# A change to a kernel

A Trainium2 kernel in Tile. Each change is traced through the code before it is run; then its result is given, and at the end why.

## The inputs

From the reference program:

~~~python
kernel_name = 'mk_gnn_ffn_d2_gnn_r16_3b7cc6'
~~~

The reference program's inputs, by name, type and shape:

~~~text
x: float32 [6250, 256]
src: int32 [100000]
dst: int32 [100000]
edge_type_16: int32 [100000]
edge_weight1: float32 [100000, 1]
L0_gnn_W: float32 [256, 8, 32]
L0_gnn_att_src: float32 [8, 32]
L0_gnn_att_dst: float32 [8, 32]
L0_gnn_bias: float32 [256]
L0_ffn_router_w: float32 [32, 256]
L0_ffn_router_b: float32 [32]
L0_ffn_W1: float32 [32, 256, 64]
L0_ffn_b1: float32 [32, 64]
L0_ffn_W2: float32 [32, 64, 256]
L0_ffn_b2: float32 [32, 256]
L1_gnn_weight: float32 [16, 256, 256]
L1_ffn_Wr: float32 [256, 8]
L1_ffn_br: float32 [8]
L1_ffn_W1: float32 [8, 256, 512]
L1_ffn_b1: float32 [8, 512]
L1_ffn_W2: float32 [8, 512, 256]
L1_ffn_b2: float32 [8, 256]
L1_ffn_gamma: float32 [256]
L1_ffn_beta: float32 [256]
~~~

## The kernel

This version passes the check below. Parts that the changes do not touch are left out, as marked.

~~~python
import itertools
import math
from contextlib import ExitStack
import concourse.bass as bass
import concourse.tile as tile
from concourse import mybir
from concourse.bass import ds
from concourse.masks import make_identity
from concourse._compat import with_exitstack
F32 = mybir.dt.float32
I32 = mybir.dt.int32
AF = mybir.ActivationFunctionType
# ... lines 13 to 17 left out
PSUM = bass.MemoryType.PSUM
DRAM = bass.MemoryType.DRAM
P = 128
D = 256
KC = D // P
HEADS = 8
# ... lines 24 to 28 left out
Q = 4
# ... lines 30 to 68 left out
):
    nc = tc.nc
    N = x.shape[0]
    NG = src.shape[0]
# ... lines 73 to 75 left out
    HA = D + HEADS
    HW = HA + HEADS
    RING = 16
    CHUNKS = [(0, 6), (6, 22), (22, NT)]
    blocks = [(t, min(4, NT - 1 - t), P) for t in range(0, NT - 1, 4)]
    blocks.append((NT - 1, 1, TAIL))
# ... lines 82 to 86 left out
    dram = ctx.enter_context(tc.tile_pool(name="dram", bufs=1, space=DRAM))
# ... lines 88 to 137 left out
    class Chunk:
        def __init__(self, a, b, x_sort=None):
            self.a, self.b, self.nt = a, b, b - a
            self.xt = (min(N, b * P) - a * P + E1 * (P - 1)) // P
            self.x_sort, self.sorted, self.free, self.taken = x_sort, False, lambda: True, []
            if x_sort is None:
                self.x_sort = dram.tile([self.xt * P, 2 * D], F32, name=f"x_sort{a}_{b}")
            self.y_sort = dram.tile([self.xt * P, D], F32, name=f"y_sort{a}_{b}")
    largest = max(CHUNKS, key=lambda c: min(N, c[1] * P) - c[0] * P)
    chunks = [Chunk(*largest)]
    chunks = [chunks[0] if c == largest else Chunk(*c, x_sort=chunks[0].x_sort) for c in CHUNKS]
# ... lines 149 to 177 left out
        nc.vector.tensor_scalar(o, off, float(P), None, op0=ALU.is_lt)
# ... lines 179 to 183 left out
    with tc.tile_pool(name="prep", bufs=1) as prep, tc.tile_pool(name="prep_p", bufs=1, space=PSUM) as prep_p:
# ... lines 185 to 291 left out
    with tc.tile_pool(name="ga", bufs=2) as pa, tc.tile_pool(name="ga1", bufs=1) as pa1, \
            tc.tile_pool(name="ga_p", bufs=2, space=PSUM) as pp:
# ... lines 294 to 304 left out
        nc.vector.tensor_scalar(wa[:, :, HA:HW], wa[:, :, D:HA], NEG_SLOPE, None, op0=ALU.mult)
        mx = pa1.tile([P, 2 * HEADS], F32, name="mx")
        nc.vector.memset(mx, -3e38)
        for t0, n, r in blocks:
# ... lines 309 to 312 left out
            xT = transpose_block(pp, pa, lambda j: x0[:r, j, :], n, r, 2)
            hb = pa.tile([P, 4, HW], F32, name="hb")
            for j in range(n):
                ph = pp.tile([P, D + 3 * HEADS], F32, name="ph")
# ... lines 317 to 321 left out
                nc.vector.tensor_tensor(mx[:r, :HEADS], ph[:r, D:HA], mx[:r, :HEADS], ALU.max)
                nc.vector.scalar_tensor_tensor(mx[:r, HEADS:], ph[:r, D:HA], -1.0, mx[:r, HEADS:],
                                               op0=ALU.mult, op1=ALU.max)
            node_dma(nc.scalar, hb, H_tab, t0, n, r, True)
        pm = pp.tile([2 * HEADS, P], F32, name="pm", bufs=1)
# ... lines 327 to 329 left out
        pb = bcast_row(pp, pa1, mc, 2 * HEADS, "amax")
# ... lines 331 to 340 left out
    class Group:
# ... lines 342 to 367 left out
        def block(self, ring=False):
            b = self.bk[0:1, 0:1] if self.dynamic else meta[0:1, int(ring), self.g : self.g + 1]
            return nc.values_load(b, engines=(DVE,), min_val=0, max_val=RING - 1 if ring else NT - 1,
# ... lines 371 to 378 left out
        def onehot(self, weighted):
            n = P if self.dynamic else QW
            oh = self.pool.tile([P, T, n], F32, name="oh")
            column = lambda a: a.rearrange("p (t o) -> p t o", o=1).to_broadcast([P, T, n])
            nc.vector.tensor_tensor(oh, iota[:, None, :n].to_broadcast([P, T, n]), column(self.rl), ALU.is_equal)
            if weighted:
                nc.vector.tensor_tensor(oh, oh, column(self.w), ALU.mult)
            return oh
        def load_dst(self):
            n = GE if self.dynamic else QT * P
            self.db = self.pool.tile([P, n], I32, name="db", bufs=1 if self.dynamic else 2)
            if self.dynamic:
                nc.sync.dma_start(self.db, dst_rows[ds(self.g, 1), :].to_broadcast([P, GE]))
                return
            for q in range(Q):
                nc.scalar.dma_start(self.db[q * QW : (q + 1) * QW, :],
                                    bass.AP(tensor=dst.tensor, offset=dst.offset + self.g * GE + q * n,
                                            ap=[[0, QW], [1, n]]))
        def load_terms(self, aw):
            for q in range(Q):
                r = nc.values_load(qlo[0:1, q, self.g : self.g + 1], engines=(SP,), min_val=0, max_val=N - 1,
                                   skip_runtime_bounds_check_because="at most N - 1 by the minimum")
                nc.sync.dma_start(aw[q * QW : (q + 1) * QW, q, :], ad_tab[ds(r, QW), :])
            self.aw = aw
        def onehot_t(self):
            n = T if self.dynamic else QT
            oT = self.pool.tile([P, n, P], F32, name="oT")
            node = self.win(2) if self.dynamic else qnode[:, self.g : self.g + 1]
            nc.scalar.activation(oT, self.db.rearrange("p (t e) -> p t e", t=n), AF.Abs, bias=node, scale=-1.0)
            nc.scalar.activation(oT, oT, AF.Relu, bias=ones[:, 0:1], scale=-1.0)
            return oT
# ... lines 410 to 414 left out
        def quarters(self, psum, oh, vals, width):
            ps = psum.tile([P, 512], F32, name="qagg")
            for u in range(QT):
                for q in range(Q):
                    t = q * QT + u
                    nc.tensor.matmul(ps[q * QW : (q + 1) * QW, :width], lhsT=oh[:, t, :], rhs=vals[:, t, :width],
                                     start=u == 0, stop=u == QT - 1)
            return ps
        def leave(self, ps, width):
            qs = self.pool.tile([P, width], F32, name="qs")
            nc.scalar.copy(qs, ps[:, :width])
            pl = self.pool.tile([P, P], F32, name="pl")
            nc.vector.tensor_scalar(pl, iota, qrow[:, self.g : self.g + 1], None, op0=ALU.is_equal)
            return qs, pl
        def place(self, psum, parts, width):
            qs, pl = parts
            ps = psum.tile([P, 512], F32, name="agg")
            nc.tensor.matmul(ps[:, :width], lhsT=pl, rhs=qs, start=True, stop=True)
            return ps
        def add(self, ps, width, acc, ring=False):
            b = self.block(ring)
            for w in range(2):
                a = acc[:, ds(b + w, 1), :width].rearrange("p o c -> p (o c)")
                nc.vector.scalar_tensor_tensor(a, ps[:, :width], self.win(w), a, op0=ALU.mult, op1=ALU.add)
    def gat_rows(gr):
        return gr.gather(H_tab[:, :], gr.idx0, HW, "hs", 1 if gr.dynamic else 4)
    def gat_dest(gr):
        oT = gr.onehot_t()
        if not gr.dynamic:
            return oT, gr.aw
        b = gr.block()
        aw = gr.pool.tile([P, 2 * HEADS], F32, name="aw")
        nc.vector.tensor_scalar(aw, adsh[:, ds(b, 1), :].rearrange("p o c -> p (o c)"), gr.win(0), None, op0=ALU.mult)
        nc.vector.scalar_tensor_tensor(aw, adsh[:, ds(b + 1, 1), :].rearrange("p o c -> p (o c)"), gr.win(1), aw,
                                       op0=ALU.mult, op1=ALU.add)
        return oT, aw
    def gat_pick(gr, parts, psum):
        oT, aw = parts
        pq = psum.tile([P, 512], F32, name="pe")
        ex = pq[:, T * 2 * HEADS : T * 3 * HEADS].rearrange("p (t h) -> p t h", t=T)
        if gr.dynamic:
            pe = pq[:, : T * 2 * HEADS].rearrange("p (t h) -> p t h", t=T)
            for t in range(T):
                nc.tensor.matmul(pe[:, t, :], lhsT=oT[:, t, :], rhs=aw, start=True, stop=True)
            return pe, ex
        w = Q * 2 * HEADS
        for u in range(QT):
            nc.tensor.matmul(pq[:, u * w : (u + 1) * w], lhsT=oT[:, u, :], rhs=aw.rearrange("p q h -> p (q h)"),
                             start=True, stop=True)
        return pq[:, : QT * w].rearrange("p (u q h) -> p q u h", u=QT, q=Q), ex
    def gat_terms(gr, hs, dest):
        pe, ex = dest
        z = gr.pool.tile([P, T, 2 * HEADS], F32, name="z")
        split = (lambda a: a) if gr.dynamic else (lambda a: a.rearrange("p (q u) h -> p q u h", u=QT))
        nc.vector.tensor_tensor(split(z), split(hs[:, :, D:]), pe, ALU.add)
        dz = gr.pool.tile([P, T, HEADS], F32, name="dz")
        nc.vector.tensor_tensor(dz, z[:, :, :HEADS], z[:, :, HEADS:], ALU.max)
        if gr.dynamic or gr.g == NG - 1:
            nc.vector.tensor_scalar_min(dz, dz, 0.0)
        nc.scalar.activation(ex, dz, AF.Exp)
        nc.scalar.copy(hs[:, :, D:HA], ex)
    def gat_scale(hs, dest):
        hv = hs[:, :, :D].rearrange("p t (h d) -> p t h d", h=HEADS)
        pv = dest[1].rearrange("p t (h o) -> p t h o", o=1)
        nc.vector.tensor_tensor(hv, hv, pv.to_broadcast([P, T, HEADS, HD]), ALU.mult)
    def gat_whole(gr, psum, acc):
        hs = gat_rows(gr)
        gr.load_dst()
        dest = gat_pick(gr, gat_dest(gr), psum)
        gat_terms(gr, hs, dest)
        gat_scale(hs, dest)
        gr.add(gr.mult(psum, gr.onehot(False), hs, HA), HA, acc)
    def rgcn_rows(gr):
        return gr.gather(T_tab.rearrange("n r o -> (n r) o"), gr.idx1, D, "ts", 1 if gr.dynamic else 4)
    def rgcn_whole(gr, psum, acc):
        hs = rgcn_rows(gr)
        gr.add(gr.mult(psum, gr.onehot(True), hs, D), D, acc)
    def group_windows(pool, body):
        with tc.For_i(0, NG, 1) as g:
            gr = Group(pool, g, True)
# ... lines 495 to 504 left out
    def own_max(gr, psum):
        hs = gr.gather(H_tab[:, :], gr.idx0, HW, "hs", 1)
        gr.load_dst()
        oT = gr.onehot_t()
        b = gr.block()
        mk = gr.pool.tile([P, T * P], F32, name="mk")
        nc.vector.tensor_scalar(mk, oT.rearrange("p t e -> p (t e)"), 1.0, BIG, op0=ALU.subtract, op1=ALU.mult)
# ... lines 512 to 527 left out
    with tc.If(flag(1) > 0):
        with tc.tile_pool(name="own", bufs=1) as po, tc.tile_pool(name="own_p", bufs=2, space=PSUM) as pp:
            nc.vector.memset(mt, -BIG)
            group_windows(po, lambda gr: own_max(gr, pp))
    with tc.tile_pool(name="sh", bufs=1) as ph:
# ... lines 533 to 539 left out
        nc.sync.dma_start(ad_tab.rearrange("(b p) h -> p b h", p=P), adsh)
    es_mt.close()
    class Flow:
        def __init__(self, es, bufs, psum_bufs):
            self.open, self.bufs = 0, 1
            self.ready = False
            enter = lambda name, **kw: es.enter_context(tc.tile_pool(name=name, **kw))
            self.c, self.rt = enter("fl_c", bufs=1), enter("fl_r", bufs=bufs)
            self.ex, self.tp = enter("fl_x", bufs=2), enter("fl_t", bufs=2)
            self.pt = enter("fl_pt", bufs=1, space=PSUM)
            self.pb = enter("fl_pb", bufs=psum_bufs, space=PSUM)
            self.wr = self.c.tile([P, KC, NREL, D], F32, name="wr")
            self.gb = self.c.tile([P, D], F32, name="gb")
            self.rwT = self.c.tile([P, KC, E1], F32, name="rwT")
            self.rb = self.c.tile([P, E1], F32, name="rb")
            self.ecol = self.c.tile([P, E1], F32, name="ecol")
            self.before = self.c.tile([P, P], F32, name="before")
            self.hid = [self.c.tile([H1 + 1, 2, P], F32, name=f"hid{i}") for i in range(2)]
        def consts(self, zero):
            yield
            nc.vector.tensor_scalar(self.ecol, iota[:, :E1], float(-E1), None, op0=ALU.add)
            nc.vector.tensor_scalar(self.before, iota[:, :P], pcol[:, 0:1], None, op0=ALU.is_gt)
            for h in self.hid:
                nc.vector.memset(h[H1 : H1 + 1, :, :], 1.0)
            nc.sync.dma_start(self.gb, row_bcast(gat_bias, D))
            nc.sync.dma_start(self.rb, row_bcast(router_b, E1))
            rw = self.rt.tile([E1, D], F32, name="xs2", bufs=4)
            nc.sync.dma_start(rw, router_w)
            zr = self.rt.tile([P, 2 * D], F32, name="xs2", bufs=4)
            nc.vector.memset(zr, 0.0)
            pr = self.pb.tile([P, 512], F32, name="pb")
            for k in range(KC):
                nc.tensor.transpose(pr[:, k * E1 : (k + 1) * E1], rw[:, k * P : (k + 1) * P], ident[:E1, :E1])
            nc.vector.tensor_copy(self.rwT, pr[:, : KC * E1].rearrange("p (k e) -> p k e", k=KC))
            nc.sync.dma_start(w_tab.rearrange("e p w -> p e w"), zr[:, None, : B1C + 4].to_broadcast([P, E1, B1C + 4]))
            for k in range(KC):
                nc.sync.dma_start(w_tab[:, :, k * H1 : (k + 1) * H1], f1_w1[:, k * P : (k + 1) * P, :])
            nc.sync.dma_start(w_tab[:, :H1, W2C:B1C], f1_w2)
            nc.sync.dma_start(w_tab[:, H1, W2C:B1C], f1_b2)
            nc.sync.dma_start(w_tab[:, :H1, B1C], f1_b1)
            yield
            for c in range(zero.shape[0] // P):
                nc.sync.dma_start(zero[c * P : (c + 1) * P, :], zr)
                if c % 4 == 3:
                    yield
            self.ready = True
            for r in range(NREL):
                nc.sync.dma_start(self.wr[:, :, r, :], rel_w[r].rearrange("(k p) o -> p k o", p=P))
                if r % 2 == 1:
                    yield
        def norm(self, pool, get, put, n, r, tag, scalar):
            mv, rs = ln_stats(pool, get, n, r, tag)
            yield
            if scalar:
                nb = pool.tile([P, 4], F32, name="nb" + tag)
                nc.vector.scalar_tensor_tensor(nb[:r, :n], mv[:r, :n, 0], -1.0, rs[:r, :n], op0=ALU.mult, op1=ALU.mult)
            for j in range(n):
                if scalar:
                    nc.scalar.activation(put(j), get(j), AF.Identity, bias=nb[:r, j : j + 1], scale=rs[:r, j : j + 1])
                else:
                    nc.vector.tensor_scalar(put(j), get(j), mv[:r, j, 0:1], rs[:r, j : j + 1],
                                            op0=ALU.subtract, op1=ALU.mult)
        def take(self, ck, sums, ready):
            pool = self.rt
            for t0, n, r in steps_of(ck.a, ck.b, 4):
                while self.open == self.bufs:
                    yield None
                self.open += 1
                xr = pool.tile([P, 4, 2 * D], F32, name="xr", bufs=1)
                node_dma(nc.sync, xr[:, :, :D], x, t0, n, r, False)
                while not ready(t0 + n):
                    yield None
                blk = sums.block(t0, n, r)
                den = pool.tile([P, 4, HEADS], F32, name="den")
                nc.vector.tensor_scalar_max(den[:r, :n, :], blk[:, :, D:], 1e-36)
                nc.vector.reciprocal(den[:r, :n, :], den[:r, :n, :])
                o = xr[:r, :n, D:]
                for j in range(n):
                    nc.vector.tensor_tensor(
                        o[:, j, :].rearrange("p (h d) -> p h d", h=HEADS),
# ... lines 620 to 634 stand in the diff
            run = pool.tile([P, E1], F32, name="run", bufs=nch)
            nc.vector.memset(run, 0.0)
            me = pool.tile([P, ck.nt], F32, name="me", bufs=nch)
            nc.vector.memset(me, float(-E1))
            rsl = pool.tile([P, ck.nt], F32, name="rsl", bufs=nch)
            for i, (t0, n, r) in enumerate(steps_of(ck.a, ck.b, 4)):
                while len(ck.taken) <= i:
                    yield None
                xr = ck.taken[i]
                xT = pool.tile([P, KC, 4 * P], F32, name="xT", bufs=1)
                nn = (n - 1) * P + r
                for k in range(KC):
                    pt = self.pt.tile([P, 512], F32, name="pt") if k == 0 else self.pb.tile([P, 512], F32, name="pb")
# ... lines 648 to 653 stand in the diff
                    for k in range(KC):
                        nc.tensor.matmul(pl[:r, j * E1 : (j + 1) * E1], lhsT=xT[:, k, j * P : j * P + r],
                                         rhs=self.rwT[:, k, :], start=k == 0, stop=k == KC - 1)
                lg = pool.tile([P, 4, E1], F32, name="lg")
                nc.vector.tensor_tensor(lg[:r, :n, :], pl[:r, : n * E1].rearrange("p (n e) -> p n e", n=n),
                                        self.rb[:r, None, :].to_broadcast([r, n, E1]), ALU.add)
                mxl = pool.tile([P, 4, 1], F32, name="mxl")
                nc.vector.tensor_reduce(mxl[:r, :n, :], lg[:r, :n, :], AX.X, ALU.max)
                eq = pool.tile([P, 4, E1], F32, name="eq", bufs=1)
                nc.vector.tensor_tensor(eq[:r, :n, :], lg[:r, :n, :], mxl[:r, :n, :].to_broadcast([r, n, E1]),
                                        ALU.is_equal)
                eb = self.ecol[:r, None, :].to_broadcast([r, n, E1])
                nc.vector.tensor_tensor(eq[:r, :n, :], eq[:r, :n, :], eb, ALU.mult)
                mer = me[:r, t0 - a : t0 - a + n].rearrange("p (n o) -> p n o", o=1)
                nc.vector.tensor_reduce(mer, eq[:r, :n, :], AX.X, ALU.min)
                oe = pool.tile([P, 4, E1], F32, name="oe", bufs=1)
                if r < P:
                    nc.vector.memset(oe, 0.0)
                nc.vector.tensor_tensor(oe[:r, :n, :], mer.to_broadcast([r, n, E1]), eb, ALU.is_equal)
                yield 2.0, 1.7
                pk = self.pb.tile([P, 512], F32, name="pb")
                w = n * E1
                nc.tensor.matmul(pk[:, :w], lhsT=self.before, rhs=oe[:, :n, :], start=True, stop=True)
                nc.tensor.matmul(pk[:, w : 2 * w], lhsT=ones, rhs=oe[:, :n, :], start=True, stop=True)
                rj = pool.tile([P, 4, E1], F32, name="rj", bufs=1)
                for j in range(n):
                    nc.vector.tensor_tensor(rj[:, j, :], pk[:, j * E1 : (j + 1) * E1], run, ALU.add)
                    nc.vector.tensor_tensor(run, pk[:, w + j * E1 : w + (j + 1) * E1], run, ALU.add)
# ... lines 682 to 688 stand in the diff
            ci, ti, tn = row("ci", I32), row("ti", I32), row("tn")
            nc.vector.tensor_scalar(ci, run, float(P - 1), None, op0=ALU.add)
            nc.vector.tensor_single_scalar(ti, ci, 7, op=ALU.arith_shift_right)
            nc.vector.tensor_copy(tn, ti)
            up = tn
            for i in range(5):
                nx = row(f"up{i}")
                w = 1 << i
                nc.vector.tensor_copy(nx[:, :w], up[:, :w])
                nc.vector.tensor_add(nx[:, w:], up[:, w:], up[:, : E1 - w])
                up = nx
            off = row("off")
            nc.vector.tensor_sub(off, up, tn)
            nc.vector.tensor_scalar(off, off, float(P), None, op0=ALU.mult)
            yield 0, 3.0
            slf = pool.tile([P, ck.nt], F32, name="slf", bufs=nch)
            for q0 in range(0, ck.nt, 4):
                n = min(4, ck.nt - q0)
                so = pool.tile([P, 4, E1], F32, name="lg")
                nc.vector.tensor_tensor(so[:, :n, :], me[:, q0 : q0 + n].rearrange("p (n o) -> p n o", o=1)
                                        .to_broadcast([P, n, E1]), self.ecol[:, None, :].to_broadcast([P, n, E1]),
                                        ALU.is_equal)
                nc.vector.tensor_tensor(so[:, :n, :], so[:, :n, :], off[:, None, :].to_broadcast([P, n, E1]), ALU.mult)
                nc.vector.tensor_reduce(slf[:, q0 : q0 + n].rearrange("p (n o) -> p n o", o=1), so[:, :n, :], AX.X, ALU.add)
            nc.vector.tensor_tensor(slf, slf, rsl, ALU.add)
            ck.slot = pool.tile([P, ck.nt], I32, name="slot", bufs=nch)
            nc.vector.tensor_copy(ck.slot, slf)
            le = row("le")
            nc.vector.tensor_scalar(le, up, pcol[:, 0:1], None, op0=ALU.is_le)
            cnt = pool.tile([P, 1], F32, name="cnt", bufs=1)
            nc.vector.tensor_reduce(cnt, le, AX.X, ALU.add)
            while not (ck.free() and self.ready):
                yield None
            def rows(j):
                r = P if a + j < NT - 1 else TAIL
                xs2 = pool.tile([P, 2 * D], F32, name="xs2", bufs=4)
                node_dma(nc.sync, xs2[:, None, :], x1_tab, a + j, 1, r, False)
                return r, xs2
            ahead = [rows(j) for j in range(min(3, ck.nt))]
            yield 0, 3.4
            pc = self.pb.tile([P, 512], F32, name="pb")
            nc.tensor.matmul(pc[0:1, :P], lhsT=cnt, rhs=ident, start=True, stop=True)
            ck.xe = pool.tile([1, ck.xt], I32, name="xe", bufs=nch)
            nc.vector.tensor_scalar_min(ck.xe, pc[0:1, : ck.xt], float(E1 - 1))
            for j in range(ck.nt):
                r, xs2 = ahead.pop(0)
                nc.gpsimd.indirect_dma_start(
                    out=ck.x_sort[:, :], out_offset=bass.IndirectOffsetOnAxis(ap=ck.slot[:r, j : j + 1], axis=0),
# ... lines 737 to 762 stand in the diff
                    ph = self.pb.tile([P, 512], F32, name="pb")
                    hid = lv["hid"] = self.hid[s % 2]
                    for j in range(n):
                        for k in range(KC):
                            nc.tensor.matmul(ph[:H1, j * P : (j + 1) * P], lhsT=lv["w"][j][:, k * H1 : (k + 1) * H1],
                                             rhs=xT[:, k, j * P : (j + 1) * P], start=k == 0, stop=k == KC - 1)
                    for j in range(n):
                        nc.scalar.activation(hid[:H1, j, :], ph[:H1, j * P : (j + 1) * P], AF.Relu,
                                             bias=lv["w"][j][:H1, B1C : B1C + 1])
                if 2 <= s < np_ + 2:
                    lv = live[s - 2]
                    c, n, xs = lv["c"], lv["n"], lv["xs"]
                    pt = self.pt.tile([P, 4 * P], F32, name="pt")
                    for k in range(KC):
                        for j in range(n):
                            nc.tensor.transpose(pt[:, (k * 2 + j) * P : (k * 2 + j + 1) * P], xs[:, j, D + k * P : D + (k + 1) * P], ident)
                    xT = lv["xT"] = pool.tile([P, KC, 2 * P], F32, name="xTe")
                    nc.scalar.copy(xT[:, :, : n * P], pt.rearrange("p (k c) -> p k c", k=KC)[:, :, : n * P])
                if 2 <= s < np_ + 2:
                    lv = live[s - 2]
                    for j in range(lv["n"]):
                        w = pool.tile([P, B1C + 4], F32, name="w", bufs=6)
                        nc.sync.dma_start(w, w_tab[ds(lv["e"][j], 1)].rearrange("o p w -> (o p) w"))
                        lv["w"].append(w)
                if s < np_:
                    c, n = pairs[s]
                    lv = live[s] = {"c": c, "n": n, "e": [], "w": []}
                    xs = lv["xs"] = pool.tile([P, 2, 2 * D], F32, name="xs", bufs=5)
                    nc.sync.dma_start(xs[:, :n, :], xs_rows[:, c : c + n, :])
                    for j in range(n):
# ... lines 793 to 798 stand in the diff
            self.after(ck)
        def products(self, ck):
            pool = self.tp
            bl = steps_of(ck.a, ck.b, 2)
            live = {}
            def fetch(i):
                t0, n, r = bl[i]
                yg = pool.tile([P, 2, D], F32, name="yg", bufs=2)
                for j in range(n):
                    q = t0 - ck.a + j
                    nc.gpsimd.indirect_dma_start(
                        out=yg[:r, j, :], out_offset=None, in_=ck.y_sort[:, :],
                        in_offset=bass.IndirectOffsetOnAxis(ap=ck.slot[:r, q : q + 1], axis=0))
                node_dma(nc.sync, yg, x2_tab, t0, n, r, True)
                live[i] = [yg, None, None]
            def norm(i):
                t0, n, r = bl[i]
                yg = live[i][0]
                xl = pool.tile([P, 2, D], F32, name="xl2")
                live[i][1] = xl
                return self.norm(pool, lambda j: yg[:r, j, :], lambda j: xl[:r, j, :], n, r, "t", True)
            def transpose(i):
                t0, n, r = bl[i]
                xl = live[i][1]
                pt = self.pt.tile([P, 4 * P], F32, name="pt")
                xT = pool.tile([P, KC, 2 * P], F32, name="xTt")
                nn = (n - 1) * P + r
                for k in range(KC):
                    for j in range(n):
                        nc.tensor.transpose(pt[:, (k * 2 + j) * P : (k * 2 + j) * P + r], xl[:r, j, k * P : (k + 1) * P],
# ... lines 829 to 843 stand in the diff
                nm = None
                for j in range(n):
                    for h in range(NREL // 4):
                        for q in range(2):
                            tr = pool.tile([P, 2, D], F32, name="tr", bufs=3)
                            q0 = 4 * h + 2 * q
                            pr = self.pb.tile([P, 512], F32, name="pb")
                            for k in range(KC):
                                nc.tensor.matmul(pr[:r, :], lhsT=xT[:, k, j * P : j * P + r],
                                                 rhs=self.wr[:, k, q0 : q0 + 2, :], start=k == 0, stop=k == KC - 1)
                            o2 = tr[:r].rearrange("p q o -> p (q o)")
                            nc.scalar.copy(o2, pr[:r, :])
                            if u == 0 and i + 2 < len(bl):
                                fetch(i + 2)
                            if u in (2, 4) and i + 1 < len(bl):
                                nm = norm(i + 1) if nm is None else nm
                                next(nm, None)
                            if u == 6 and i + 1 < len(bl):
                                transpose(i + 1)
                            u += 1
                            for lo, hi in row_parts(r):
                                b = (t0 + j) * P
                                nc.sync.dma_start(T_tab[b + lo : b + hi, q0 : q0 + 2, :], tr[lo:hi])
                            yield 1.9, 0.2
                del live[i]
    class Ring:
        def __init__(self, tile_):
            self.t, self.drained = tile_, 0
        def block(self, t0, n, r):
            s0 = t0 % RING
            if s0 == 0 and t0:
                nc.vector.tensor_tensor(self.t[:, 0, :], self.t[:, 0, :], self.t[:, RING, :], ALU.add)
                nc.vector.memset(self.t[:, RING, :], 0.0)
            return self.t[:r, s0 : s0 + n, :]
        def clear(self, t0, n):
            nc.vector.memset(self.t[:, t0 % RING : t0 % RING + n, :], 0.0)
            self.drained = t0 + n
    class Sums:
        def __init__(self, tile_):
            self.t = tile_
        def block(self, t0, n, r):
            return self.t[:r, t0 : t0 + n, :]
        def clear(self, t0, n):
            pass
    drained = []
    with ExitStack() as es_flow:
        flow = Flow(es_flow, 2, 3)
        es = ExitStack()
        pg = es.enter_context(tc.tile_pool(name="ge", bufs=2))
        pr1 = es.enter_context(tc.tile_pool(name="ge1", bufs=1))
        pp = es.enter_context(tc.tile_pool(name="ge_p", bufs=2, space=PSUM))
        pi = es.enter_context(tc.tile_pool(name="ge_i", bufs=1, space=PSUM))
        aws = [pr1.tile([P, Q, 2 * HEADS], F32, name=f"aw{i}") for i in range(3)]
        for a in aws:
            nc.vector.memset(a, 0.0)
        ring = Ring(pr1.tile([P, RING + 1, HA], F32, name="ring"))
        nc.vector.memset(ring.t, 0.0)
        done = [-1]
        def ready(tiles):
            return done[0] >= min(NG - 1, tiles * P * NG // N + 1)
        flow.after = lambda ck: tails.append(flow.products(ck))
        for before_ck, ck in zip([None] + chunks, chunks):
            ck.free = lambda c=before_ck: c is None or c.sorted
        takes = [flow.take(ck, ring, ready) for ck in chunks]
        for ck in chunks:
            ck.taken = []
        routes = [flow.route(ck) for ck in chunks]
        runs, tails = [], []
        def step(kind):
            q = (takes, routes, runs, tails)[kind]
            while q:
                c = next(q[0], -1)
                if c == -1:
                    q.pop(0)
                    if kind == 1:
                        runs.append(flow.experts(chunks[len(chunks) - len(q) - 1]))
                    continue
                return c
            return None
        left = [0.0, 0.0]
        def fill(pe, dve, limits):
            left[:] = min(left[0], 0) + pe, min(left[1], 0) + dve
            any_ = False
            for kind, limit in enumerate(limits):
                for _ in range(limit):
                    if left[0] <= 0 or (kind < 3 and left[1] <= 0):
                        break
                    c = step(kind)
                    if c is None:
                        break
# ... lines 934 to 976 stand in the diff
        need = fg.tile([1, 2, NG], F32, name="need")
        g0 = 0
        for g in range(1, NG + 1):
            if g == NG or drained[g] != drained[g0]:
                nc.vector.memset(need[:, 0, g0:g], float(drained[g0] * P))
                nc.vector.memset(need[:, 1, g0:g], float((drained[g0] + RING - 1) * P))
                g0 = g
        nc.vector.tensor_tensor(need[:, 0, :], need[:, 0, :], lob[0:1, :], ALU.is_gt)
        nc.vector.tensor_tensor(need[:, 1, :], need[:, 1, :], lob[0:1, :], ALU.is_le)
        nc.vector.tensor_tensor(need[:, 0, :], need[:, 0, :], need[:, 1, :], ALU.max)
        bad = fg.tile([1, 2], F32, name="bad")
        nc.vector.tensor_reduce(bad[:, 0:1], need[:, 0, :], AX.X, ALU.max)
        nc.vector.tensor_copy(bad[:, 1:2], flags[:, 0:1])
        nc.vector.tensor_tensor(bad[:, 0:1], bad[:, 0:1], bad[:, 1:2], ALU.max)
        nc.vector.tensor_copy(flags[:, 2:3], bad[:, 0:1])
    with tc.If(flag(2) > 0):
        with tc.tile_pool(name="gr", bufs=1) as pg, tc.tile_pool(name="gr_p", bufs=1, space=PSUM) as pp:
            nc.vector.memset(acc, 0.0)
            group_windows(pg, lambda gr: gat_whole(gr, pp, acc))
        with ExitStack() as es_flow:
            flow = Flow(es_flow, 1, 2)
            for _ in flow.consts(whole.x_sort):
                pass
            flow.after = lambda ck: None
            taking, routing = flow.take(whole, Sums(acc), lambda t: True), flow.route(whole)
            while next(routing, -1) != -1:
                next(taking, -1)
            for w in (flow.experts(whole), flow.products(whole)):
                for _ in w:
                    pass
    def x2_rows():
        nc.vector.memset(acc[:, NT - 1 :, :], 0.0)
        for t0, n, r in blocks:
            node_dma(nc.sync, acc[:, t0 : t0 + n, :D], x2_tab, t0, n, r, False)
    x2_rows()
    with tc.tile_pool(name="re", bufs=2) as pg, tc.tile_pool(name="re_p", bufs=3, space=PSUM) as pp:
        groups = [Group(pg, g, False) for g in range(NG)]
        last = None
        for g in range(NG + 1):
            if g < NG:
                hs = rgcn_rows(groups[g])
                ps = groups[g].quarters(pp, groups[g].onehot(True), hs, D)
            if last is not None:
                groups[g - 1].add(groups[g - 1].place(pp, groups[g - 1].leave(last, D), D), D, acc)
            last = ps
    with tc.If(flag(0) > 0):
        with tc.tile_pool(name="rr", bufs=1) as pg, tc.tile_pool(name="rr_p", bufs=2, space=PSUM) as pp:
            x2_rows()
            group_windows(pg, lambda gr: rgcn_whole(gr, pp, acc))
    NFC = F2 // P
    with tc.tile_pool(name="f2c", bufs=1) as pc, tc.tile_pool(name="f2", bufs=2) as pf:
        xn = pc.tile([P, NT, D], F32, name="xn")
        wrt = pc.tile([P, KC, E2], F32, name="wrt")
        nc.sync.dma_start(wrt, f2_wr.rearrange("(k p) e -> p k e", p=P))
        br = pc.tile([P, E2], F32, name="br")
        nc.sync.dma_start(br, row_bcast(f2_br, E2))
        gm = pc.tile([P, D], F32, name="gm")
        nc.sync.dma_start(gm, row_bcast(gamma, D))
        bt = pc.tile([P, D], F32, name="bt")
        nc.sync.dma_start(bt, row_bcast(beta, D))
        we1 = pc.tile([P, 2, KC, F2], F32, name="we1")
        we2 = pc.tile([P, 2, NFC, D], F32, name="we2")
        be1 = pc.tile([P, 2, NFC], F32, name="be1")
        be2 = pc.tile([P, 2, D], F32, name="be2")
        cb = pc.tile([P, D], F32, name="cb")
        with tc.tile_pool(name="f2r_p", bufs=1, space=PSUM) as pp:
            psm = [pp.tile([P, 1], F32, name=f"psm{k}") for k in range(KC)]
            for t0, n, r in blocks:
                ln_block(pf, lambda j: acc[:r, t0 + j, :D], lambda j: xn[:r, t0 + j, :], n, r, "r")
                for j in range(n):
                    for k in range(KC):
                        nc.tensor.matmul(psm[k], lhsT=xn[:r, t0 + j, k * P : (k + 1) * P], rhs=ones[:r, 0:1],
                                         start=t0 + j == 0, stop=t0 + j == NT - 1)
            mean = pc.tile([P, KC], F32, name="mean")
            for k in range(KC):
                nc.vector.tensor_scalar(mean[:, k : k + 1], psm[k], 1.0 / N, None, op0=ALU.mult)
            plg = pp.tile([P, E2], F32, name="plg")
            for k in range(KC):
                nc.tensor.matmul(plg, lhsT=mean[:, k : k + 1].to_broadcast([P, P]), rhs=wrt[:, k, :],
                                 start=k == 0, stop=k == KC - 1)
            small = itertools.count()
            def row(w=E2):
                return pc.tile([P, w], F32, name=f"s{next(small)}")
# ... lines 1060 to 1098 left out
            for i in range(2):
                e = e01[:, i : i + 1]
                for base, per, parts in ((0, D, KC), (KC, F2, NFC)):
                    ef = row(1)
                    nc.vector.scalar_tensor_tensor(ef, e, float(per), pcol[:, 0:1], op0=ALU.mult, op1=ALU.add)
                    for c in range(parts):
# ... lines 1105 to 1121 left out
        with tc.tile_pool(name="f2_t", bufs=2, space=PSUM) as pt, tc.tile_pool(name="f2_h", bufs=3, space=PSUM) as phd, \
                tc.tile_pool(name="f2_o", bufs=3, space=PSUM) as pot:
# ... lines 1124 to 1154 left out
def kernel(**inputs):
# ... lines 1156 to 1160 left out
    for name in _INS:
# ... lines 1162 to 1167 left out
        args.append(nc.dram_tensor(f"in_{name}_dram", a.shape, mybir.dt.from_np(a.dtype), kind="ExternalInput").ap())
    shape = inputs["x"].shape
    args.append(nc.dram_tensor("out_0_dram", shape, F32, kind="ExternalOutput").ap())
# ... lines 1171 to 1174 left out
~~~

## The check

Each version is built for the chip and then run in the instruction-level simulator with its race detector on. The run must end, and the outputs must be finite and agree with the reference within bounds. A version can fail by a data race, a semaphore race, a deadlock, NaN or inf, wrong values, a read of memory that it has not written, or a refusal by the build. The simulator fills memory that was never written with NaN and refuses most reads of bytes that still belong to an earlier tile. Tile gives a tile its slot at its first write; tiles of one tag take their slots in the order in which the code first writes them, while other ready work may be reordered; a deadlock over slots is found when the kernel is built.

## Change 1, to the kernel above

~~~diff
--- before.py
+++ after.py
@@ -620,15 +620,14 @@
                         blk[:, j, :D].rearrange("p (h d) -> p h d", h=HEADS),
                         den[:r, j, :].rearrange("p (h o) -> p h o", o=1).to_broadcast([r, HEADS, HD]), ALU.mult)
                 sums.clear(t0, n)
-                yield 0, 3.5
                 nc.vector.tensor_tensor(o, o, self.gb[:r, None, :].to_broadcast([r, n, D]), ALU.add)
                 nc.vector.scalar_tensor_tensor(xr[:r, :n, :D], o, 0.0, xr[:r, :n, :D], op0=ALU.max, op1=ALU.add)
-                yield 0, 2.4
+                yield 0, 5.9
                 for _ in self.norm(pool, lambda j: xr[:r, j, :D], lambda j: xr[:r, j, D:], n, r, "f", True):
                     yield 0, 2.6
+                yield 0, 0.3
                 node_dma(nc.sync, xr, x1_tab, t0, n, r, True)
                 ck.taken.append(xr)
-                yield 0, 0.3
         def route(self, ck):
             pool, a = self.rt, ck.a
             nch = len(chunks)
@@ -648,6 +647,7 @@
                     for j in range(n):
                         nc.tensor.transpose(pt[:, j * P : j * P + r], xr[:r, j, D + k * P : D + (k + 1) * P], ident[:r, :r])
                     nc.scalar.copy(xT[:, k, :nn], pt[:, :nn])
+                self.open -= 1
                 yield 1.6, 0
                 pl = self.pb.tile([P, 512], F32, name="pb")
                 for j in range(n):
@@ -682,7 +682,6 @@
                 nc.vector.tensor_tensor(rj[:, :n, :], rj[:, :n, :], oe[:, :n, :], ALU.mult)
                 nc.vector.tensor_reduce(rsl[:, t0 - a : t0 - a + n].rearrange("p (n o) -> p n o", o=1), rj[:, :n, :],
                                         AX.X, ALU.add)
-                self.open -= 1
                 yield 0.6, 2.3
             def row(name, dt=F32):
                 return pool.tile([P, E1], dt, name=name, bufs=1)
@@ -737,26 +736,26 @@
                     in_=xs2[:r, :], in_offset=None)
                 if j + 3 < ck.nt:
                     ahead.append(rows(j + 3))
-                if j % 4 == 3:
+                if j % 8 == 7:
                     yield 0, 0.1
         def experts(self, ck):
             pool = self.ex
             xs_rows = ck.x_sort.rearrange("(c p) d -> p c d", p=P)
             ys_rows = ck.y_sort.rearrange("(c p) d -> p c d", p=P)
             pairs = [(c, min(2, ck.xt - c)) for c in range(0, ck.xt, 2)]
-            live = {}
+            live, late = {}, []
             np_ = len(pairs)
-            for s in range(np_ + 4):
-                if s >= 4:
+            for s in range(np_ + 5):
+                if 4 <= s < np_ + 4:
                     lv = live.pop(s - 4)
                     c, n, hid = lv["c"], lv["n"], lv["hid"]
                     po = self.pb.tile([P, 512], F32, name="pb")
                     for j in range(n):
                         nc.tensor.matmul(po[:, j * D : (j + 1) * D], lhsT=hid[:, j, :], rhs=lv["w"][j][: H1 + 1, W2C:B1C], start=True, stop=True)
-                    ys = pool.tile([P, 2, D], F32, name="ys")
+                    ys = pool.tile([P, 2, D], F32, name="ys", bufs=2)
                     nc.vector.scalar_tensor_tensor(ys[:, :n, :], po[:, : n * D].rearrange("p (n d) -> p n d", n=n), 0.0,
                                                    lv["xs"][:, :n, :D], op0=ALU.max, op1=ALU.add)
-                    nc.sync.dma_start(ys_rows[:, c : c + n, :], ys[:, :n, :])
+                    late.append((c, n, ys))
                 if 3 <= s < np_ + 3:
                     lv = live[s - 3]
                     n, xT = lv["n"], lv["xT"]
@@ -793,6 +792,9 @@
                         lv["e"].append(nc.values_load(
                             ck.xe[0:1, c + j : c + j + 1], engines=(SP,), min_val=0, max_val=E1 - 1,
                             skip_runtime_bounds_check_because="at most E1 - 1 by the minimum"))
+                if len(late) > 1 or s == np_ + 4:
+                    c, n, ys = late.pop(0)
+                    nc.sync.dma_start(ys_rows[:, c : c + n, :], ys[:, :n, :])
                 if s == np_ + 1:
                     ck.sorted = True
                 yield 3.0, 0.8
@@ -829,15 +831,15 @@
                                             ident[:r, :r])
                 nc.scalar.copy(xT[:, :, :nn], pt.rearrange("p (k c) -> p k c", k=KC)[:, :, :nn])
                 live[i][2] = xT
+            yield None
             fetch(0)
             if len(bl) > 1:
                 fetch(1)
-            yield 0, 0
-            yield 0, 0
+            yield None
             for _ in norm(0):
-                yield 0, 1.2
+                pass
+            yield None
             transpose(0)
-            yield 0.6, 0
             for i, (t0, n, r) in enumerate(bl):
                 xT = live[i][2]
                 u = 0
@@ -934,43 +936,45 @@
                     any_ = True
                     left[:] = left[0] - c[0], left[1] - c[1]
             return any_
-        boot = flow.consts(chunks[0].x_sort)
-        groups = [Group(pg, g, False) for g in range(NG)]
-        for g in range(2):
-            groups[g].load_dst()
-            groups[g].load_terms(aws[g % 3])
-        dest = {0: gat_pick(groups[0], gat_dest(groups[0]), pp)}
-        rows, hots, aggs, sums = {}, {}, {}, {}
-        for g in range(NG + 3):
-            if g < NG:
-                rows[g] = gat_rows(groups[g])
-            if g >= 3:
-                drained.append(ring.drained)
-                groups[g - 3].add(sums.pop(g - 3), HA, ring.t, True)
-                done[0] = g - 3
-            if 2 <= g < NG + 2:
-                parts = groups[g - 2].leave(aggs.pop(g - 2), HA)
-            if g < NG:
-                hots[g] = groups[g].onehot(False)
-            if g + 1 < NG:
-                oT = gat_dest(groups[g + 1])
-            if g + 2 < NG:
-                groups[g + 2].load_dst()
-                groups[g + 2].load_terms(aws[(g + 2) % 3])
-            next(boot, None)
-            fill(6.5, 5.0, (1, 1, 2, 9))
-            if 2 <= g < NG + 2:
-                sums[g - 2] = groups[g - 2].place(pi, parts, HA)
-            if g + 1 < NG:
-                dest[g + 1] = gat_pick(groups[g + 1], oT, pp)
-            if 0 < g <= NG:
-                gat_scale(rows[g - 1], dest[g - 1])
-                aggs[g - 1] = groups[g - 1].quarters(pi, hots.pop(g - 1), rows.pop(g - 1), HA)
-            if g < NG:
-                gat_terms(groups[g], rows[g], dest[g])
+        with tc.manual_schedule():
+            boot = flow.consts(chunks[0].x_sort)
+            groups = [Group(pg, g, False) for g in range(NG)]
+            for g in range(2):
+                groups[g].load_dst()
+                groups[g].load_terms(aws[g % 3])
+            dest = {0: gat_pick(groups[0], gat_dest(groups[0]), pp)}
+            rows, hots, aggs, sums = {}, {}, {}, {}
+            for g in range(NG + 3):
+                if g < NG:
+                    rows[g] = gat_rows(groups[g])
+                if g >= 3:
+                    drained.append(ring.drained)
+                    groups[g - 3].add(sums.pop(g - 3), HA, ring.t, True)
+                    done[0] = g - 3
+                if 2 <= g < NG + 2:
+                    parts = groups[g - 2].leave(aggs.pop(g - 2), HA)
+                if g < NG:
+                    hots[g] = groups[g].onehot(False)
+                if g + 1 < NG:
+                    oT = gat_dest(groups[g + 1])
+                if g + 2 < NG:
+                    groups[g + 2].load_dst()
+                    groups[g + 2].load_terms(aws[(g + 2) % 3])
+                next(boot, None)
+                fill(6.5, 5.0, (1, 1, 2, 9))
+                if 2 <= g < NG + 2:
+                    sums[g - 2] = groups[g - 2].place(pi, parts, HA)
+                if g + 1 < NG:
+                    dest[g + 1] = gat_pick(groups[g + 1], oT, pp)
+                if 0 < g <= NG:
+                    gat_scale(rows[g - 1], dest[g - 1])
+                    aggs[g - 1] = groups[g - 1].quarters(pi, hots.pop(g - 1), rows.pop(g - 1), HA)
+                if g < NG:
+                    gat_terms(groups[g], rows[g], dest[g])
         es.close()
-        while fill(4.0, 8.0, (1, 1, 1, 9)):
-            pass
+        with tc.manual_schedule():
+            while takes or routes or runs or tails:
+                fill(4.0, 8.0, (1, 1, 1, 9))
     accp = ctx.enter_context(tc.tile_pool(name="acc", bufs=1))
     acc = accp.tile([P, NB, HA], F32, name="acc")
     with tc.tile_pool(name="fg", bufs=1) as fg:
~~~

### Trace

1. Hunks in order.
 - `take`: two yields merge into `yield 0, 5.9`. The `yield 0, 0.3` moves ahead of the x1_tab store and `ck.taken.append(xr)`. Tag `xr`, bufs=1.
 - `route`: `self.open -= 1` moves up to just after the xT copies. Tags `xr`, `xT`.
 - `route` scatter: it yields every 8 tiles. Tag `xs2`, 4 slots.
 - `experts`: one more trip, with the y_sort store deferred through `late`. Tag `ys`, 2 slots.
 - `products`: the prologue yields None. Tags `yg`, `xl2`, `xTt`, `pt`.
 - Main loop: unchanged body inside `tc.manual_schedule()`. The drain loop becomes `while takes or routes or runs or tails`, also inside it.

2. `xr`. Can the next take overwrite a block still in use? `while self.open == self.bufs` with bufs 1 holds take until route has run `self.open -= 1`. By then the transposes reading `xr[:r, j, D + ...]` are emitted, and the later route lines do not read `xr`. The other reader, the x1_tab store, is emitted before `ck.taken.append(xr)`, hence before route touches the block. Every reader precedes the next first write in code, so Tile's release covers both. Closed.

3. The moved yield and the last block. After its last append the generator ends, `step` pops it and goes on to the next chunk's take, which meets `open == 1` and yields None. Route then finds `len(ck.taken) > i`. In the fallback, `while next(routing, -1) != -1: next(taking, -1)` alternates the two, and None is not -1. No block is lost.

4. Pace. The ring lives in `pr1`, which `es.close()` closes, so does any take run later than it used to? Old block: steps at 3.5, 2.4, 2.6 and 0.3, then two more route steps before open falls, about 6 fills. New block:
 - fill 1: DVE 5.0 - 5.9 = -0.9
 - fill 2: 4.1 - 2.6
 - fill 3: 0.3
 - fill 4: store and append, with route's transposes in the same fill if budget is left

 That is about 4 fills, with the same total cost of 8.8. Takes go no slower by this count. Draining faster could break ring windows, but `drained` is recorded again and `need` compares it with `lob`, raising `flag(2)`, which recomputes everything with `whole`. Values stay guarded.

5. `xs2`. Three tiles start ahead. Trip j pops one, scatters it, then `rows(j + 3)` takes the fourth slot. At j=1, `rows(4)` needs tile 0's slot, whose scatter was emitted at j=0. In consts, `zr` finishes before `self.ready = True`, and rows wait on `self.ready`. The yield spacing changes none of this.

6. `late`, by hand.
 - s=4: ys0 is appended, length 1, no pop.
 - s=5: ys1 is written in the second slot, length 2, ys0 is stored.
 - s=6: ys2 needs ys0's slot, whose store was emitted at s=5.
 - s=np_+3: the last ys is appended and the one before it is stored.
 - s=np_+4: the guard `4 <= s < np_ + 4` skips the pop from `live`, and the remaining ys is stored.

 That gives np_ appends, and np_-1 pops plus 1. With np_=1, the s=5 trip stores it. The rebinding of `c, n, ys` comes after every other use in the trip. `self.after(ck)` follows the last store, so the y_sort gathers are traced after all writes and Tile sees the read-after-write. Two slots suffice.

7. `products`. `norm` yields once. `for _ in norm(0): pass` runs it to its end, so xl2 is written before `transpose(0)`. yg0 and yg1 fill two slots, and `fetch(2)` at u==0 follows norm(0)'s reads and yg0's x2_tab read-in. None makes `fill` break for that kind, so the old drain `while fill(...)` could have ended early. The new condition looks at the queues.

8. Does the new drain loop end? `done[0]` reaches NG-1 at g = NG+2, so `ready` is true. `ck.free` follows the previous chunk's `sorted` at s = np_+1, still reached. `self.ready` comes from `boot`, whose yields are unchanged. A tails None still advances its generator. Negative `left` grows by 4 and 8 each call. It ends.

9. `manual_schedule`: if it holds each engine to code order, a slot whose release sits later in code than the write needing it could lock. Tags, at trip g:
 - `hs` 4 slots, 2 live. `oh` 2 slots: oh(g) is written after quarters(g-2) in trip g-1.
 - `db`: db(g+1) is read by `gat_dest` before db(g+2) is loaded.
 - `oT`, `qs`, `pl`, `z`, `dz`: used up within the trip.
 - `agg`, 1 slot: add(g-3) precedes place(g-2). `qagg`, 1 slot: leave(g-2) precedes quarters(g-1).
 - `pb` and `pt`: each tile is written and read between two yields, so interleaved generators never hold one. `oe` crosses a yield, but one route runs at a time.
 - `w`: at most 4 live of 6. `xs`: xs(s-4) is read at the head of trip s, before xs(s) takes the fifth slot.

10. `pe`, 2 slots, is the exception. In trip g, `gat_pick(g+1)` first writes pe(g+1) while pe(g) awaits `gat_terms(g)` and pe(g-1) awaits `gat_scale(rows[g-1], dest[g-1])`, the next line. So PE's write waits on a VectorE instruction later in code. Is there a cycle? The Trainium skill's architecture page says each engine has its own instruction stream and they meet only at semaphores. `gat_scale(g-1)` needs `ex` and `hs` from trip g-1. VectorE's earlier work in trip g needs only PE work emitted before `gat_pick(g+1)` (fill segments, place(g-3)). ScalarE's earlier work in trip g (`leave`, `onehot_t`, fill copies) needs quarters(g-2) and fill matmuls, also earlier. PE parks, VectorE reaches `gat_scale`, and the slot frees. With order per engine there is no cycle. A single strict order across engines would lock at g=1. The printed lines do not define which holds, so this remains a risk, not a finding.

11. Spot checks. PSUM is 1 + 3 + 2 + 2 = 8 banks, unchanged. SBUF tags and sizes are unchanged, as `ys` already had bufs=2 from its pool. aws[(g+2)%3] was last read by gat_pick(g-1) in trip g-2, before its reload in trip g. No new operand form appears. Tile still generates the semaphores. The bodies of `ln_stats` and `gather` are left out and unchanged.

12. Weighing. Moved open count, deferred stores, prologue and drain condition all close. The riskiest point is `pe` with three tiles due on two slots under fixed order. It is closed by `gat_scale(rows[g - 1], dest[g - 1])` running on another engine and needing nothing after `gat_pick(g+1)`. If ordering is global, the first failure would be a deadlock at build. The forecast is a pass, with that reservation.

Verdict before the run: it passes the check (chance of passing: 70 in 100).

### Result

The version passed the check. It also gave the right result on a Trainium2 chip.

## Why change 1 passed

A near version produced NaN or inf:

~~~text
NonfiniteError: T_tab_93 has 15360 nan elements, 46.875% of the runs that the gather moves
~~~

From that version to this one:

~~~diff
--- before.py
+++ after.py
@@ -974,6 +974,6 @@
         es.close()
         with tc.manual_schedule():
-            while fill(4.0, 8.0, (1, 1, 1, 9)):
-                pass
+            while takes or routes or runs or tails:
+                fill(4.0, 8.0, (1, 1, 1, 9))
     accp = ctx.enter_context(tc.tile_pool(name="acc", bufs=1))
     acc = accp.tile([P, NB, HA], F32, name="acc")
~~~

The version holds because the drain now stops on empty queues, `while takes or routes or runs or tails:`. The rule comes from the code. `fill` sets `any_ = True` only after a step returns something other than None, and None breaks that kind's turn.

This change also turned the prologue of `products` into three `yield None`, where the passing kernel had `yield 0, 0`, `yield 0, 1.2` and `yield 0.6, 0`. Those tuples kept `any_` true, which is what protected the old `while fill(4.0, 8.0, (1, 1, 1, 9)): pass`.

In the near version, once takes, routes and runs are empty, a `products` generator entering its prologue uses up a whole call on one None. `fill` then returns False and the loop ends with that generator still in `tails`. Its `nc.sync.dma_start(T_tab[...], tr[lo:hi])` lines are never emitted, so those rows keep the simulator's NaN.

The message fits: 15360 is 46.875% of 32768, the elements that the gather moves, which is 60 of 128 rows of `D` = 256. The last chunk is likely the missing one; `NT` and the gather's indices are left out, so the share cannot be recounted.

Both versions have `tc.manual_schedule()`, the early `self.open -= 1` and the `late` stores, so none of these by itself makes the NaN. Each later call resumes the prologue until it yields costs again, so the new loop ends.

The trace in hindsight. The forecast was right. Step 7 decided it: None breaks `fill` for that kind, "so the old drain `while fill(...)` could have ended early", which is the near version's failure. Step 8 supplied termination.

Step 7 is false in "yg0's x2_tab read-in": `node_dma(nc.sync, yg, x2_tab, t0, n, r, True)` is a store, as the same flag on `xr` to x1_tab shows. The slot argument stands, since that access is also emitted before `fetch(2)`. The other numbers recount, among them 8.8, np_-1 pops plus 1, and 8 banks.

Step 10 rested on a guess about `manual_schedule`. The pass settles that the late `gat_scale` does not lock the two `pe` slots. Step 9 takes the `hs` count from the printed `gat_rows`, which passes it to a `gather` that is left out.

To carry over. When a cooperative generator's yields change from costs to None, check every loop that uses "some step returned a value" as its stop condition: the loop should test the queues, or work still queued is dropped silently and its table rows stay unwritten.
